# A change to a kernel

A Trainium2 kernel in Tile for eight cores. Each change is traced through the code before it is run; then its result is given, and at the end why.

## The inputs

From the reference program:

~~~python
kernel_name = 'mk_prb_d1_jaxref_r4_c44b06'
~~~

The reference program's inputs, by name, type and shape, before any split over the cores:

~~~text
L0_attn_x: bfloat16 [2, 2048, 256]
L0_attn_W_Q: bfloat16 [16, 64, 256]
L0_attn_b_Q: bfloat16 [16, 64]
L0_attn_W_K: bfloat16 [16, 64, 256]
L0_attn_b_K: bfloat16 [16, 64]
L0_attn_W_V: bfloat16 [16, 64, 256]
L0_attn_b_V: bfloat16 [16, 64]
L0_attn_W_O: bfloat16 [16, 256, 64]
L0_attn_b_O: bfloat16 [256]
L0_ffn_router_weight: bfloat16 [32, 256]
L0_ffn_e_score_correction_bias: bfloat16 [32]
L0_ffn_gate_up_proj: bfloat16 [32, 256, 256]
L0_ffn_down_proj: bfloat16 [32, 256, 128]
L0_ffn_shared_gate: bfloat16 [512, 256]
L0_ffn_shared_up: bfloat16 [512, 256]
L0_ffn_shared_down: bfloat16 [256, 512]
~~~

## The kernel

This version passes the check below.

~~~python
import numpy as np
import ml_dtypes
import concourse.bass as bass
import concourse.tile as tile
from concourse import mybir
from concourse.kernels.custom_comms.mesh import (
    tile_mesh_allgather_device,
    tile_mesh_alltoall_device,
    tile_mesh_reducescatter_device,
)
BF = mybir.dt.bfloat16
F32 = mybir.dt.float32
I32 = mybir.dt.int32
ALU = mybir.AluOpType
ACTF = mybir.ActivationFunctionType
AX = mybir.AxisListType
GROUPS = [list(range(8))]
ROW = 288
ONES2 = float(np.array([0x3F803F80], np.uint32).view(np.float32)[0])
def input_shard_spec():
    heads = ("core_b", "hbm")
    every = ("core_a", "core_b", "hbm")
    return {
        "L0_attn_W_Q": (heads, None, None),
        "L0_attn_W_K": (heads, None, None),
        "L0_attn_W_V": (heads, None, None),
        "L0_attn_b_Q": (heads, None),
        "L0_attn_b_K": (heads, None),
        "L0_ffn_gate_up_proj": (every, None, None),
        "L0_ffn_down_proj": (every, None, None),
    }
def _consts():
    bf = ml_dtypes.bfloat16
    p = np.arange(128)
    ident = np.eye(128)
    same = (p[:, None] // 64) == (p[None, :] // 64)
    tri = (same & (p[:, None] <= p[None, :])).astype(np.float32)
    e = p // 32
    pre = ((e[:, None] == e[None, :]) & (p[:, None] < p[None, :])).astype(np.float32)
    alle = (e[:, None] == e[None, :]).astype(np.float32)
    cbf = np.stack([ident, tri, pre, alle], axis=1).astype(bf)
    j = (p % 32) // 8
    r = p % 8
    base = r * 8 + j * 2
    cf = np.zeros((128, 28), np.float32)
    cf[:, 0] = base
    cf[:, 1] = base + 1
    cf[:, 2] = 4096 + p
    cf[:, 4:20] = (np.arange(16)[None, :] % 4) * 128 + p[:, None]
    for k in range(4):
        cf[:, 20 + k] = e == k
        cf[:, 24 + k] = -1.0 * (e == k)
    return cbf, cf
def kernel(tc: tile.TileContext, ins: dict, outs: list) -> None:
    nc = tc.nc
    out = outs[0]
    x = ins["L0_attn_x"]
    cbf_np, cf_np = _consts()
    cbf_d = nc.inline_tensor(cbf_np, name="cbf_const")
    cf_d = nc.inline_tensor(cf_np, name="cf_const")
    tab_mine = nc.dram_tensor("tab_mine", [512, ROW], BF)
    tab_all = nc.dram_tensor("tab_all", [4096, ROW], BF)
    part_d = nc.dram_tensor("part_d", [4096 + 128, 256], BF)
    rout_d = nc.dram_tensor("rout_d", [512, 256], BF)
    from contextlib import ExitStack
    ctx = ExitStack()
    sb = ctx.enter_context(tc.sbuf_pool(name="sb", bufs=1))
    wk = ctx.enter_context(tc.sbuf_pool(name="wk", bufs=2))
    pp = ctx.enter_context(tc.psum_pool(name="pp", bufs=1))
    ET = mybir.EngineType
    def ps_s():
        return pp.tile([128, 2, 512], F32, name="ps_s", tag="s", bufs=2)
    def ps_st(dt=F32, n=512):
        return pp.tile([128, n], dt, name="ps_st", tag="st", bufs=2)
    def ps_mi(dt=F32, n=512):
        return pp.tile([128, n], dt, name="ps_mi", tag="mi", bufs=1)
    with ctx, nc.allow_non_contiguous_dma(reason="small loads"), tc.manual_schedule(
        engines={ET.PE, ET.Activation, ET.DVE, ET.Pool, ET.SP}
    ):
        def load_T(eng, name, src, rows, cols):
            t = sb.tile([128, cols // 128, rows], BF, name=name)
            eng.dma_start_transpose(out=t[:], in_=src)
            return t
        pid = nc.sync.partition_id()
        xf = x.rearrange("b t d -> (b t) d")
        xt = []
        for c in range(4):
            t = sb.tile([128, 4, 256], BF, name=f"xt{c}")
            nc.sync.dma_start(
                out=t[:],
                in_=xf[bass.ds(pid // 4 * 2048 + c * 512, 512), :].rearrange("(t p) d -> p t d", p=128),
            )
            xt.append(t)
        wkT = load_T(nc.scalar, "wkT", ins["L0_attn_W_K"].rearrange("h k d -> (h k) d"), 256, 256)
        wqT = load_T(nc.scalar, "wqT", ins["L0_attn_W_Q"].rearrange("h k d -> (h k) d"), 256, 256)
        wvT = load_T(nc.scalar, "wvT", ins["L0_attn_W_V"].rearrange("h k d -> (h k) d"), 256, 256)
        cb = sb.tile([128, 4, 128], BF, name="cb")
        nc.gpsimd.dma_start(out=cb[:], in_=cbf_d[:, :, :])
        ident, tri, pre_m, alle = cb[:, 0, :], cb[:, 1, :], cb[:, 2, :], cb[:, 3, :]
        bqk = sb.tile([128, 4], BF, name="bqk")
        nc.gpsimd.dma_start(out=bqk[:, 2:4], in_=ins["L0_attn_b_K"].rearrange("(a h) k -> (h k) a", a=2))
        nc.gpsimd.dma_start(out=bqk[:, 0:2], in_=ins["L0_attn_b_Q"].rearrange("(a h) k -> (h k) a", a=2))
        pidg = nc.gpsimd.partition_id()
        xo = sb.tile([128, 4, 256], BF, name="xo")
        for b in range(2):
            nc.sync.dma_start(
                out=xo[b * 64:(b + 1) * 64, :, :],
                in_=x[b, :, :].rearrange("(j r p) d -> r p j d", r=8, p=64)[bass.ds(pid, 1), :, :, :].rearrange("r p j d -> (r p) j d"),
            )
        cf = sb.tile([128, 28], F32, name="cf")
        nc.sync.dma_start(out=cf[:], in_=cf_d[:, :])
        eb = sb.tile([128, 32], BF, name="eb")
        nc.sync.dma_start(out=eb[:], in_=ins["L0_ffn_e_score_correction_bias"][:].unsqueeze(0).broadcast_to([128, 32]))
        rwT = load_T(nc.sync, "rwT", ins["L0_ffn_router_weight"][:, :], 32, 256)
        wo_n = sb.tile([128, 2, 16, 64], BF, name="wo_n")
        for dt_ in range(2):
            nc.sync.dma_start(
                out=wo_n[:, dt_, :, :],
                in_=ins["L0_attn_W_O"][:, dt_ * 128:(dt_ + 1) * 128, :].rearrange("h d k -> d h k"),
            )
        sgT = load_T(nc.sync, "sgT", ins["L0_ffn_shared_gate"][:, :], 512, 256)
        suT = load_T(nc.sync, "suT", ins["L0_ffn_shared_up"][:, :], 512, 256)
        sdT = load_T(nc.sync, "sdT", ins["L0_ffn_shared_down"][:, :], 256, 512)
        guT = load_T(nc.sync, "guT", ins["L0_ffn_gate_up_proj"].rearrange("e o h -> (e o) h"), 1024, 256)
        dnT = load_T(nc.sync, "dnT", ins["L0_ffn_down_proj"].rearrange("e h i -> (e h) i"), 1024, 128)
        woT = sb.tile([128, 8, 256], BF, name="woT")
        for dt_ in range(2):
            nc.sync.dma_start_transpose(
                out=woT[:, :, dt_ * 128:(dt_ + 1) * 128],
                in_=wo_n[:, dt_, :, :].rearrange("p h k -> p (h k)"),
            )
        bv = sb.tile([128, 8], BF, name="bv")
        nc.sync.dma_start(out=bv[:], in_=ins["L0_attn_b_V"].rearrange("(a h) k -> (h k) a", a=8))
        bo = sb.tile([128, 256], BF, name="bo")
        nc.sync.dma_start(out=bo[:], in_=ins["L0_attn_b_O"][:].unsqueeze(0).broadcast_to([128, 256]))
        wz = sb.tile([128, 512], BF, name="wz")
        nc.gpsimd.memset(wz[:], 0.0)
        def warm_pe(n, w=512):
            for _ in range(n):
                ps = ps_s()
                for k in range(2):
                    nc.tensor.matmul(out=ps[:, k, 0:w], lhsT=wz[:, 0:128], rhs=wz[:, 0:w], start=True, stop=True)
        warm_pe(10)
        QA = [sb.tile([128, 2048], BF, name=f"QA{h}") for h in range(4)]
        KA = [sb.tile([128, 2048], BF, name=f"KA{h}") for h in range(4)]
        V = sb.tile([128, 16, 4, 65], BF, name="V")
        for h in range(4):
            lo = (1 - h % 2) * 64
            nc.vector.memset(QA[h][lo:lo + 64, :].bitcast(F32), 0.0)
            nc.gpsimd.memset(KA[h][lo:lo + 64, :].bitcast(F32), ONES2)
        mcols = [sb.tile([128, 128], BF, name=f"mcol{k}") for k in range(6)]
        for t in mcols:
            nc.gpsimd.memset(t[:], 0.0)
        nc.gpsimd.memset(V[:, :, :, 64:65], 1.0)
        zt = sb.tile([128, 256], BF, name="zt")
        nc.gpsimd.memset(zt[:], 0.0)
        nc.sync.dma_start(
            out=part_d[:, :].rearrange("(n p) c -> p n c", p=128),
            in_=zt[:].unsqueeze(1).broadcast_to([128, 33, 256]),
        )
        iota5 = sb.tile([128, 512], F32, name="iota5")
        nc.gpsimd.iota(iota5[:], [[1, 512]], base=0, channel_multiplier=0, allow_small_or_imprecise_dtypes=True)
        warm = sb.tile([128, 1], F32, name="warm")
        nc.vector.memset(warm[:], 1.0)
        eps = sb.tile([128, 1], F32, name="eps")
        nc.vector.memset(eps[:], 1e-5)
        nc.scalar.activation(out=warm[:], in_=warm[:], func=ACTF.Sqrt)
        bqf = sb.tile([128, 4], F32, name="bqf")
        bq8 = sb.tile([128, 2], F32, name="bq8")
        nc.gpsimd.tensor_copy(out=bqf[:], in_=bqk[:])
        nc.gpsimd.tensor_scalar(out=bq8[:], in0=bqf[:, 0:2], scalar1=0.125, scalar2=None, op0=ALU.mult)
        def ln_stats(src, nm):
            st = wk.tile([128, 4, 6], F32, name=f"st_{nm}", tag="lnst")
            mv = sb.tile([128, 4, 2], F32, name=f"mv_{nm}")
            for i in range(4):
                nc.vector.bn_stats(out=st[:, i, :], in_=src[:, i, :])
            for i in range(4):
                nc.vector.bn_aggr(out=mv[:, i, :], in_=st[:, i, :])
            rs = sb.tile([128, 4], F32, name=f"rs_{nm}")
            nc.scalar.activation(out=rs[:], in_=mv[:, :, 1], func=ACTF.Sqrt, bias=eps[:, 0:1])
            return mv, rs
        xnT = [sb.tile([128, 2, 512], BF, name=f"xnT{c}") for c in range(4)]
        def ln_chunk(c, mv, rs):
            nc.vector.reciprocal(out=rs[:], in_=rs[:])
            xn = wk.tile([128, 4, 256], BF, name="xn")
            for i in (3, 0, 1, 2):
                (nc.gpsimd if i == 3 else nc.vector).tensor_scalar(
                    out=xn[:, i, :], in0=xt[c][:, i, :], scalar1=mv[:, i, 0:1], scalar2=rs[:, i:i + 1],
                    op0=ALU.subtract, op1=ALU.mult,
                )
            pt = ps_st(BF, 1024)
            for dt_ in range(2):
                for i in range(4):
                    nc.tensor.transpose(
                        out=pt[:, dt_ * 512 + i * 128: dt_ * 512 + (i + 1) * 128],
                        in_=xn[:, i, dt_ * 128:(dt_ + 1) * 128], identity=ident,
                    )
            return pt
        def kq_mm(ps, wT, c, pr):
            for dt_ in range(2):
                nc.tensor.matmul(
                    out=ps, lhsT=wT[:, dt_, pr * 128:(pr + 1) * 128], rhs=xnT[c][:, dt_, :],
                    start=dt_ == 0, stop=dt_ == 1,
                )
        def k_evac(ps, c, pr):
            for par in range(2):
                rows = slice(par * 64, par * 64 + 64)
                nc.scalar.activation(
                    out=KA[2 * pr + par][rows, c * 512:(c + 1) * 512], in_=ps[rows], func=ACTF.Identity,
                    bias=bqf[rows, 2 + pr:3 + pr], scale=1.0,
                )
        def q_evac(ps, c, pr):
            for par in range(2):
                rows = slice(par * 64, par * 64 + 64)
                nc.scalar.activation(
                    out=QA[2 * pr + par][rows, c * 512:(c + 1) * 512], in_=ps[rows], func=ACTF.Identity,
                    bias=bq8[rows, pr:pr + 1], scale=0.125,
                )
        def k_pair(c, pr):
            ps = ps_mi()
            kq_mm(ps[:], wkT, c, pr)
            k_evac(ps[:], c, pr)
        def q_pair(c, pr):
            ps = ps_mi()
            kq_mm(ps[:], wqT, c, pr)
            q_evac(ps[:], c, pr)
        def v_half(c, hf, ps):
            for k in range(2):
                i = hf * 2 + k
                for dt_ in range(2):
                    nc.tensor.matmul(
                        out=ps[:, k * 256:(k + 1) * 256], lhsT=xnT[c][:, dt_, i * 128:(i + 1) * 128],
                        rhs=wvT[:, dt_, :], start=dt_ == 0, stop=dt_ == 1,
                    )
            nc.scalar.activation(
                out=V[:, c * 4 + hf * 2:c * 4 + hf * 2 + 2, :, 0:64],
                in_=ps.rearrange("p (t h k) -> p t h k", t=2, h=4), func=ACTF.Copy,
            )
        stages = [(c, pr) for c in range(4) for pr in range(2)]
        items = [(s, qt) for s in range(8) for qt in range(4)]
        NI = len(items)
        mxs = {}
        def unit(t, kc):
            s, qt = items[t]
            c, pr = stages[s]
            q0 = c * 512 + qt * 128
            if kc == 0:
                mxs[t] = wk.tile([128, 2, 4], F32, name="mx", bufs=6)
            ps = ps_s()
            for k in range(2):
                h = 2 * pr + (1 - k)
                rows = slice((1 - k) * 64, (1 - k) * 64 + 64)
                nc.tensor.matmul(
                    out=ps[:, k, :], lhsT=QA[h][rows, q0:q0 + 128], rhs=KA[h][rows, kc * 512:(kc + 1) * 512],
                    start=True, stop=True,
                )
            nc.vector.tensor_reduce(out=mxs[t][:, :, kc], in_=ps[:], axis=AX.X, op=ALU.max)
        def fin_max(t):
            s, qt = items[t]
            c, pr = stages[s]
            q0 = c * 512 + qt * 128
            mc = mcols[t % 6]
            nc.vector.tensor_reduce(
                out=mc[:].rearrange("p (a b) -> p a b", a=2)[:, :, 0], in_=mxs[t][:], axis=AX.X, op=ALU.max, negate=True)
        def fin_pe(t):
            s, qt = items[t]
            c, pr = stages[s]
            q0 = c * 512 + qt * 128
            pt = ps_mi(BF, 128)
            nc.tensor.transpose(out=pt[:], in_=mcols[t % 6][:], identity=ident)
            nc.scalar.activation(out=QA[2 * pr][64:65, q0:q0 + 128], in_=pt[64:65, :], func=ACTF.Copy)
            nc.scalar.activation(out=QA[2 * pr + 1][0:1, q0:q0 + 128], in_=pt[0:1, :], func=ACTF.Copy)
        sts = {}
        avs = {}
        pts = {}
        Ons = {}
        def st_step(g):
            t, k = divmod(g, 8)
            s, qt = items[t]
            c, pr = stages[s]
            h = 2 * pr + k // 4
            q0 = c * 512 + qt * 128
            ps = ps_st()
            for m in range(4):
                kt = (k % 4) * 4 + m
                nc.tensor.matmul(
                    out=ps[:, m * 128:(m + 1) * 128], lhsT=KA[h][:, kt * 128:(kt + 1) * 128],
                    rhs=QA[h][:, q0:q0 + 128], start=True, stop=True,
                )
            pt = wk.tile([128, 512], BF, name="pt", bufs=12)
            nc.scalar.activation(out=pt[:], in_=ps[:], func=ACTF.Exp)
            pts[g] = pt
        def av_step(g):
            t, k = divmod(g, 8)
            s, qt = items[t]
            c, pr = stages[s]
            par = k // 4
            h = 2 * pr + par
            if k == 0:
                avs[t] = pp.tile([128, 2, 65], F32, name="av", tag="av", bufs=1)
            av = avs[t]
            pt = pts.pop(g)
            for m in range(4):
                kt = (k % 4) * 4 + m
                nc.tensor.matmul(
                    out=av[:, par, :], lhsT=pt[:, m * 128:(m + 1) * 128], rhs=V[:, kt, h, :],
                    start=k == 0 and m == 0, stop=k == 7 and m == 3, skip_group_check=True,
                )
        a2a_src = [sb.tile([128, 8, 64], BF, name=f"a2s{s}") for s in range(8)]
        a2a_dst = [sb.tile([128, 8, 64], BF, name=f"a2d{s}") for s in range(8)]
        def av_fin(t):
            s, qt = items[t]
            avc = wk.tile([128, 2, 65], F32, name="avc")
            nc.scalar.activation(out=avc[:], in_=avs.pop(t)[:], func=ACTF.Copy)
            rl = wk.tile([128, 2], F32, name="rl")
            nc.vector.reciprocal(out=rl[:], in_=avc[:, :, 64])
            if qt == 0:
                Ons[s] = wk.tile([128, 4, 2, 64], BF, name="On")
            nc.gpsimd.tensor_tensor(
                out=Ons[s][:, qt, :, :], in0=avc[:, :, 0:64],
                in1=rl[:].unsqueeze(2).broadcast_to([128, 2, 64]), op=ALU.mult,
            )
        def a2a(s):
            pt = ps_mi(BF, 512)
            On = Ons.pop(s)
            for qt in range(4):
                nc.tensor.transpose(
                    out=pt[:, qt * 128:(qt + 1) * 128], in_=On[:, qt, :, :].rearrange("p a b -> p (a b)"), identity=ident)
            nc.scalar.activation(out=a2a_src[s][:].rearrange("p r t -> p (r t)"), in_=pt[:], func=ACTF.Copy)
            tile_mesh_alltoall_device(tc, a2a_dst[s][:], a2a_src[s][:], replica_groups=GROUPS)
        xnf = sb.tile([128, 4, 256], F32, name="xnf")
        tab = sb.tile([128, 4, ROW], BF, name="tab")
        xlo = sb.tile([128, 4, 256], BF, name="xlo")
        xoT = sb.tile([128, 2, 512], BF, name="xoT")
        xlT = sb.tile([128, 2, 512], BF, name="xlT")
        mr = sb.tile([128, 8, 16], BF, name="mr")
        pre = sb.tile([128, 4, 256], F32, name="pre")
        def own_ln():
            mv, rs = stat
            nc.vector.reciprocal(out=rs[:], in_=rs[:])
            for i in range(4):
                nc.vector.tensor_scalar(
                    out=xnf[:, i, :], in0=xo[:, i, :], scalar1=mv[:, i, 0:1], scalar2=rs[:, i:i + 1],
                    op0=ALU.subtract, op1=ALU.mult,
                )
            nc.gpsimd.tensor_copy(out=tab[:, :, 0:256], in_=xnf[:])
            nc.gpsimd.tensor_tensor(out=xlo[:], in0=xnf[:], in1=tab[:, :, 0:256], op=ALU.subtract)
        def own_T(src, dst):
            pt = ps_mi(BF, 1024)
            for dt_ in range(2):
                for i in range(4):
                    nc.tensor.transpose(
                        out=pt[:, dt_ * 512 + i * 128: dt_ * 512 + (i + 1) * 128],
                        in_=src[:, i, dt_ * 128:(dt_ + 1) * 128], identity=ident,
                    )
            nc.vector.tensor_copy(out=dst[:].rearrange("p a t -> p (a t)"), in_=pt[:])
        def router():
            plg = ps_mi(F32, 128)
            for i in range(4):
                n = 0
                for src in (xoT, xlT):
                    for dt_ in range(2):
                        nc.tensor.matmul(
                            out=plg[:, i * 32:(i + 1) * 32], lhsT=src[:, dt_, i * 128:(i + 1) * 128],
                            rhs=rwT[:, dt_, :], start=n == 0, stop=n == 3,
                        )
                        n += 1
            sc = sb.tile([128, 4, 32], F32, name="sc")
            nc.scalar.activation(out=sc[:].rearrange("p a b -> p (a b)"), in_=plg[:], func=ACTF.Exp, scale=-1.0)
            nc.vector.tensor_scalar(out=sc[:], in0=sc[:], scalar1=1.0, scalar2=None, op0=ALU.add)
            nc.vector.reciprocal(out=sc[:], in_=sc[:])
            scb = sb.tile([128, 4, 32], F32, name="scb")
            nc.vector.tensor_tensor(out=scb[:], in0=sc[:], in1=eb[:].unsqueeze(1).broadcast_to([128, 4, 32]), op=ALU.add)
            mx8 = sb.tile([128, 4, 8], F32, name="mx8")
            for i in range(4):
                nc.vector.max(out=mx8[:, i, :], in_=scb[:, i, :])
            msk = sb.tile([128, 4, 32], F32, name="msk")
            nc.vector.tensor_tensor(out=msk[:], in0=scb[:], in1=mx8[:, :, 7:8].broadcast_to([128, 4, 32]), op=ALU.is_ge)
            mk = sb.tile([128, 8, 4, 4], BF, name="mk")
            nc.vector.tensor_copy(out=mk[:], in_=msk[:].rearrange("p j (s e) -> p s j e", s=8))
            wt = sb.tile([128, 4, 32], F32, name="wt")
            nc.vector.tensor_tensor(out=wt[:], in0=sc[:], in1=msk[:], op=ALU.mult)
            wsum = sb.tile([128, 4], F32, name="wsum")
            nc.vector.tensor_reduce(out=wsum[:], in_=wt[:], axis=AX.X, op=ALU.add)
            nc.vector.tensor_scalar(out=wsum[:], in0=wsum[:], scalar1=1e-20, scalar2=None, op0=ALU.add)
            nc.vector.reciprocal(out=wsum[:], in_=wsum[:])
            nc.vector.tensor_scalar(out=wsum[:], in0=wsum[:], scalar1=2.5, scalar2=None, op0=ALU.mult)
            nc.vector.tensor_tensor(out=tab[:, :, 256:288], in0=wt[:], in1=wsum[:].unsqueeze(2).broadcast_to([128, 4, 32]), op=ALU.mult)
            tile_mesh_alltoall_device(tc, mr[:], mk[:].rearrange("p s j e -> p s (j e)"), replica_groups=GROUPS)
            nc.sync.dma_start(out=tab_mine[:, :].rearrange("(j p) f -> p j f", p=128), in_=tab[:])
            tile_mesh_allgather_device(tc, tab_all[:, :], tab_mine[:, :], replica_groups=GROUPS)
        hs = sb.tile([128, 4, 512], BF, name="hs")
        xb = sb.tile([128, 4, 256], F32, name="xb")
        sh = {}
        def sh_bias():
            bias_o = sb.tile([128, 256], F32, name="bias_o")
            bvb = sb.tile([128, 8, 128], BF, name="bvb")
            nc.gpsimd.tensor_copy(out=bvb[:], in_=bv[:].unsqueeze(2).broadcast_to([128, 8, 128]))
            ps = ps_mi(F32, 256)
            for k in range(8):
                nc.tensor.matmul(out=ps[:], lhsT=bvb[:, k, :], rhs=woT[:, k, :], start=k == 0, stop=k == 7)
            nc.vector.tensor_tensor(out=bias_o[:], in0=ps[:], in1=bo[:], op=ALU.add)
            nc.gpsimd.tensor_tensor(out=xb[:], in0=xo[:], in1=bias_o[:].unsqueeze(1).broadcast_to([128, 4, 256]), op=ALU.add)
        def sh_gate(si):
            pg = ps_mi()
            for dt_ in range(2):
                nc.tensor.matmul(out=pg[:], lhsT=sgT[:, dt_, si * 128:(si + 1) * 128], rhs=xoT[:, dt_, :], start=dt_ == 0, stop=dt_ == 1)
            th = wk.tile([128, 512], BF, name="th2")
            nc.scalar.activation(out=th[:], in_=pg[:], func=ACTF.Tanh, scale=0.5)
            a = wk.tile([128, 512], BF, name="sa", tag="eg2")
            nc.vector.scalar_tensor_tensor(out=a[:], in0=th[:], scalar=1.0, in1=pg[:], op0=ALU.add, op1=ALU.mult)
            sh[si] = a
        def sh_up(si):
            pu = ps_mi()
            for dt_ in range(2):
                nc.tensor.matmul(out=pu[:], lhsT=suT[:, dt_, si * 128:(si + 1) * 128], rhs=xoT[:, dt_, :], start=dt_ == 0, stop=dt_ == 1)
            nc.vector.tensor_tensor(out=hs[:, si, :], in0=sh.pop(si)[:], in1=pu[:], op=ALU.mult)
        def sh_down(i2):
            py = ps_mi()
            for k in range(2):
                i = i2 * 2 + k
                for si in range(4):
                    nc.tensor.matmul(out=py[:, k * 256:(k + 1) * 256], lhsT=hs[:, si, i * 128:(i + 1) * 128], rhs=sdT[:, si, :], start=si == 0, stop=si == 3)
            nc.vector.scalar_tensor_tensor(
                out=pre[:, i2 * 2:i2 * 2 + 2, :].rearrange("p a b -> p (a b)"), in0=py[:], scalar=0.5,
                in1=xb[:, i2 * 2:i2 * 2 + 2, :].rearrange("p a b -> p (a b)"), op0=ALU.mult, op1=ALU.add)
        idx_g = sb.tile([128, 16], I32, name="idx_g")
        idx_s = sb.tile([128, 16], I32, name="idx_s")
        ext = sb.tile([128, 2, 68], BF, name="ext")
        cnt = sb.tile([128, 2], BF, name="cnt")
        lsb = sb.tile([128, 128], BF, name="lsb")
        ge = sb.tile([128, 2, 2, 512], BF, name="ge")
        exm = sb.tile([128, 2, 4, 2, 68], BF, name="exm")
        r16 = sb.tile([128, 16, 68], F32, name="r16")
        def pos1():
            mperm = sb.tile([128, 4, 4, 8], BF, name="mperm")
            nc.vector.tensor_copy(out=mperm[:], in_=mr[:].rearrange("p r (j e) -> p e j r", e=4))
            pl = ps_mi(F32, 128)
            nc.tensor.matmul(out=pl[:], lhsT=tri, rhs=mperm[:].rearrange("p e j r -> p (e j r)"), start=True, stop=True)
            nc.vector.tensor_copy(out=lsb[:], in_=pl[:])
        def pos2():
            plt = ps_mi(BF, 128)
            nc.tensor.transpose(out=plt[:], in_=lsb[:], identity=ident)
            nc.vector.tensor_copy(out=ext[:, :, 0:64], in_=plt[:].rearrange("p (b t) -> p b t", b=2))
            nc.vector.tensor_copy(out=cnt[:], in_=ext[:, :, 63])
        def pos3():
            pT = ps_mi(F32, 4)
            nc.tensor.matmul(out=pT[:, 0:2], lhsT=pre_m, rhs=cnt[:], start=True, stop=True)
            nc.tensor.matmul(out=pT[:, 2:3], lhsT=alle, rhs=cnt[:, 0:1], start=True, stop=True)
            ts = sb.tile([128, 4], F32, name="ts")
            nc.vector.tensor_copy(out=ts[:, 0:3], in_=pT[:, 0:3])
            nc.vector.tensor_tensor(out=ts[:, 1:2], in0=ts[:, 1:2], in1=ts[:, 2:3], op=ALU.add)
            te = sb.tile([128, 2], F32, name="te")
            nc.vector.tensor_tensor(out=te[:], in0=ts[:, 0:2], in1=cnt[:], op=ALU.add)
            tse = sb.tile([128, 2, 2], F32, name="tse")
            nc.vector.tensor_scalar(out=tse[:, 0, :], in0=ts[:, 0:2], scalar1=512.0, scalar2=None, op0=ALU.min)
            nc.vector.tensor_scalar(out=tse[:, 1, :], in0=te[:], scalar1=512.0, scalar2=None, op0=ALU.min)
            nc.vector.tensor_copy(out=ext[:, :, 64], in_=tse[:, 0, :])
            nc.vector.tensor_tensor(out=ext[:, :, 65], in0=tse[:, 0, :], in1=ext[:, :, 64], op=ALU.subtract)
            nc.vector.tensor_copy(out=ext[:, :, 66], in_=cf[:, 0:2])
            nc.vector.memset(ext[:, :, 67:68], 1.0)
            for a in range(2):
                for b in range(2):
                    nc.vector.tensor_scalar(out=ge[:, a, b, :], in0=iota5[:], scalar1=tse[:, a, b:b + 1], scalar2=None, op0=ALU.is_ge)
        def pos4():
            for a in range(2):
                nc.vector.tensor_tensor(
                    out=exm[:, a, :, :, :].rearrange("p e b f -> p e (b f)"),
                    in0=ext[:].rearrange("p b f -> p (b f)").unsqueeze(1).broadcast_to([128, 4, 136]),
                    in1=cf[:, 20 + 4 * a:24 + 4 * a].unsqueeze(2).broadcast_to([128, 4, 136]), op=ALU.mult)
        def pos5(e):
            pr = ps_mi(F32, 272)
            for k in range(4):
                n = 0
                for a in range(2):
                    for b in range(2):
                        nc.tensor.matmul(
                            out=pr[:, k * 68:(k + 1) * 68], lhsT=ge[:, a, b, k * 128:(k + 1) * 128], rhs=exm[:, a, e, b, :],
                            start=n == 0, stop=n == 3,
                        )
                        n += 1
            nc.vector.tensor_copy(out=r16[:, e * 4:(e + 1) * 4, :].rearrange("p a b -> p (a b)"), in_=pr[:])
        def pos6():
            cl = sb.tile([128, 16], F32, name="cl")
            nc.vector.tensor_tensor(out=cl[:], in0=cf[:, 4:20], in1=r16[:, :, 64], op=ALU.subtract)
            nc.vector.tensor_tensor(out=cl[:], in0=cl[:], in1=r16[:, :, 65], op=ALU.subtract)
            cmp = sb.tile([128, 16, 64], BF, name="cmp")
            nc.vector.tensor_tensor(out=cmp[:], in0=r16[:, :, 0:64], in1=cl[:].unsqueeze(2).broadcast_to([128, 16, 64]), op=ALU.is_le)
            tok = sb.tile([128, 16], F32, name="tok")
            nc.vector.tensor_reduce(out=tok[:], in_=cmp[:], axis=AX.X, op=ALU.add)
            nc.vector.scalar_tensor_tensor(out=tok[:], in0=r16[:, :, 66], scalar=64.0, in1=tok[:], op0=ALU.mult, op1=ALU.add)
            nc.vector.tensor_tensor(out=tok[:], in0=tok[:], in1=r16[:, :, 67], op=ALU.mult)
            nc.vector.tensor_copy(out=idx_g[:], in_=tok[:])
            inv = sb.tile([128, 16], F32, name="inv")
            nc.vector.tensor_scalar(out=inv[:], in0=r16[:, :, 67], scalar1=-1.0, scalar2=1.0, op0=ALU.mult, op1=ALU.add)
            nc.vector.scalar_tensor_tensor(out=tok[:], in0=inv[:], scalar=cf[:, 2:3], in1=tok[:], op0=ALU.mult, op1=ALU.add)
            nc.vector.tensor_copy(out=idx_s[:], in_=tok[:])
        xes, wss, egs, eus = {}, {}, {}, {}
        def ex_gather(e):
            xe = wk.tile([128, 4, ROW], BF, name="xe")
            for k in range(4):
                ct = e * 4 + k
                nc.gpsimd.indirect_dma_start(
                    out=xe[:, k, :], out_offset=None, in_=tab_all[:, :],
                    in_offset=bass.IndirectOffsetOnAxis(ap=idx_g[:, ct:ct + 1].bitcast(mybir.dt.uint32), axis=0),
                )
            xes[e] = xe
        def ex_T(e):
            xe = xes[e]
            ws = wk.tile([128, 4], F32, name="ws")
            nc.gpsimd.tensor_scalar(
                out=ws[:].unsqueeze(2), in0=xe[:, :, bass.ds(256 + pidg * 4 + e, 1)], scalar1=0.5, scalar2=None, op0=ALU.mult,
            )
            wss[e] = ws
            xeT = wk.tile([128, 2, 512], BF, name="xeT")
            pt = ps_mi(BF, 1024)
            for dt_ in range(2):
                for k in range(4):
                    nc.tensor.transpose(
                        out=pt[:, dt_ * 512 + k * 128: dt_ * 512 + (k + 1) * 128],
                        in_=xe[:, k, dt_ * 128:(dt_ + 1) * 128], identity=ident,
                    )
            nc.vector.tensor_copy(out=xeT[:].rearrange("p a t -> p (a t)"), in_=pt[:])
            xes[e] = xeT
        def ex_gate(e):
            xeT = xes[e]
            pg = ps_mi()
            for dt_ in range(2):
                nc.tensor.matmul(out=pg[:], lhsT=guT[:, dt_, e * 256:e * 256 + 128], rhs=xeT[:, dt_, :], start=dt_ == 0, stop=dt_ == 1)
            g = wk.tile([128, 512], BF, name="eg2")
            nc.vector.tensor_scalar(out=g[:], in0=pg[:], scalar1=7.0, scalar2=None, op0=ALU.min)
            th = wk.tile([128, 512], BF, name="th2")
            nc.scalar.activation(out=th[:], in_=g[:], func=ACTF.Tanh, scale=0.5)
            egs[e] = (g, th)
        def ex_up(e):
            xeT = xes.pop(e)
            pu = ps_mi()
            for dt_ in range(2):
                nc.tensor.matmul(out=pu[:], lhsT=guT[:, dt_, e * 256 + 128:e * 256 + 256], rhs=xeT[:, dt_, :], start=dt_ == 0, stop=dt_ == 1)
            u = wk.tile([128, 512], BF, name="eu")
            nc.vector.tensor_scalar(out=u[:], in0=pu[:], scalar1=7.0, scalar2=-7.0, op0=ALU.min, op1=ALU.max)
            g, th = egs.pop(e)
            nc.vector.tensor_tensor(out=u[:], in0=u[:], in1=g[:], op=ALU.mult)
            hh = wk.tile([128, 512], BF, name="hh")
            nc.vector.scalar_tensor_tensor(out=hh[:], in0=th[:], scalar=1.0, in1=u[:], op0=ALU.add, op1=ALU.mult)
            eus[e] = hh
        def ex_down(e, k2):
            hh = eus[e]
            py = ps_mi()
            for k in range(2):
                kk = k2 * 2 + k
                nc.tensor.matmul(out=py[:, k * 256:(k + 1) * 256], lhsT=hh[:, kk * 128:(kk + 1) * 128], rhs=dnT[:, 0, e * 256:(e + 1) * 256], start=True, stop=True)
            for k in range(2):
                kk = k2 * 2 + k
                yw = wk.tile([128, 256], BF, name="yw", bufs=6)
                nc.scalar.activation(out=yw[:], in_=py[:, k * 256:(k + 1) * 256], func=ACTF.Copy, scale=wss[e][:, kk:kk + 1])
                ct = e * 4 + kk
                nc.gpsimd.indirect_dma_start(
                    out=part_d[:, :], out_offset=bass.IndirectOffsetOnAxis(ap=idx_s[:, ct:ct + 1].bitcast(mybir.dt.uint32), axis=0),
                    in_=yw[:], in_offset=None, compute_op=ALU.add,
                )
        rt = sb.tile([128, 4, 256], BF, name="rt")
        def routed_rs():
            tile_mesh_reducescatter_device(
                tc, rout_d[:, :], part_d[0:4096, :], "R (S n) c -> S n c", replica_groups=GROUPS,
            )
            nc.sync.dma_start(out=rt[:], in_=rout_d[:, :].rearrange("(j p) c -> p j c", p=128))
        def routed_add():
            nc.gpsimd.tensor_tensor(out=pre[:], in0=pre[:], in1=rt[:], op=ALU.add)
        def out_part(s):
            c, pr = stages[s]
            ps = ps_mi(F32, 256)
            for n in range(4):
                for b in range(2):
                    nc.tensor.matmul(
                        out=ps[b * 64:(b + 1) * 64, :], lhsT=a2a_dst[s][:, b * 4 + n, :],
                        rhs=woT[:, n * 2 + pr, :], start=n == 0, stop=n == 3,
                    )
            if pr == 0:
                nc.vector.tensor_tensor(out=pre[:, c, :], in0=ps[:], in1=pre[:, c, :], op=ALU.add)
                return
            fin = wk.tile([128, 256], BF, name="fin")
            nc.vector.tensor_tensor(out=fin[:], in0=ps[:], in1=pre[:, c, :], op=ALU.add)
            ev = wk.tile([128, 8, 256], BF, name="ev")
            tile_mesh_allgather_device(tc, ev[:], fin[:], "R p f -> S p R f", replica_groups=GROUPS)
            for b in range(2):
                (nc.sync if b else nc.scalar if c == 3 else nc.sync).dma_start(
                    out=out[b, c * 512:(c + 1) * 512, :].rearrange("(r p) d -> p r d", p=64),
                    in_=ev[b * 64:(b + 1) * 64, :, :],
                )
        bg = []
        bg += [(0, own_ln), (1, lambda: own_T(tab, xoT)), (1, lambda: own_T(xlo, xlT)), (1, router)]
        bg += [(2, lambda: q_pair(1, 0)), (2, lambda: q_pair(1, 1)), (2, sh_bias)]
        for si in range(4):
            bg += [(3, lambda si=si: sh_gate(si)), (3, lambda si=si: sh_up(si))]
        bg += [(3, lambda: sh_down(0)), (3, lambda: sh_down(1))]
        bg += [(4, lambda c=c, pr=pr: q_pair(c, pr)) for c in (2, 3) for pr in range(2)]
        bg += [(8, pos1), (8, pos2), (8, pos3), (8, pos4)]
        bg += [(9, lambda e=e: pos5(e)) for e in range(4)]
        bg += [(9, pos6), (9, lambda: ex_gather(0)), (9, lambda: ex_gather(1))]
        for e in range(4):
            t0 = 12 + 2 * e
            bg += [(t0, lambda e=e: ex_T(e)), (t0, lambda e=e: ex_gate(e)), (t0, lambda e=e: ex_up(e))]
            if e + 2 < 4:
                bg += [(t0, lambda e=e: ex_gather(e + 2))]
            bg += [(t0, lambda e=e: ex_down(e, 0)), (t0, lambda e=e: ex_down(e, 1))]
        bg += [(23, routed_rs)]
        bg += [(26, lambda: out_part(0)), (26, lambda: out_part(2)), (26, lambda: out_part(4)), (28, routed_add),
               (28, lambda: out_part(1)), (29, lambda: out_part(3)), (29, lambda: out_part(5)), (31, lambda: out_part(6))]
        bgq = list(bg)
        def xT_copy(c, pt):
            nc.vector.tensor_copy(out=xnT[c][:].rearrange("p a t -> p (a t)"), in_=pt[:])
        alt = [0]
        def ps_alt():
            alt[0] ^= 1
            return ps_mi() if alt[0] else pp.tile([128, 512], F32, name="ps_av", tag="av", bufs=1)
        def kq(which, c, pr):
            ps = ps_alt()
            kq_mm(ps[:], wkT if which == "k" else wqT, c, pr)
            (k_evac if which == "k" else q_evac)(ps[:], c, pr)
        st0 = ln_stats(xt[0], "c0")
        st1 = ln_stats(xt[1], "c1")
        T0 = ln_chunk(0, *st0)
        warm_pe(2)
        st2 = ln_stats(xt[2], "c2")
        xT_copy(0, T0)
        kq("k", 0, 0)
        kq("q", 0, 0)
        T1 = ln_chunk(1, *st1)
        warm_pe(2)
        st3 = ln_stats(xt[3], "c3")
        xT_copy(1, T1)
        kq("k", 1, 0)
        warm_pe(2)
        T2 = ln_chunk(2, *st2)
        xT_copy(2, T2)
        kq("k", 2, 0)
        warm_pe(2)
        T3 = ln_chunk(3, *st3)
        stat = ln_stats(xo, "o")
        xT_copy(3, T3)
        kq("k", 3, 0)
        units = [(t, kc) for t in range(NI) for kc in range(4)]
        units[0:8] = [(0, 0), (0, 1), (0, 2), (1, 0), (1, 1), (0, 3), (1, 2), (1, 3)]
        un = 0
        def emit_units(n):
            nonlocal un
            while un < min(n, len(units)):
                unit(*units[un])
                t_ = units[un][0]
                un += 1
                if sum(1 for u in units[:un] if u[0] == t_) == 4:
                    fin_max(t_)
        nc.scalar.activation(out=warm[:], in_=warm[:], func=ACTF.Exp)
        emit_units(8)
        alt[0] = 0
        fin_pe(0)
        G = NI * 8
        st_step(0)
        early = [lambda c=c, hf=hf: v_half(c, hf, ps_mi()[:]) for c in range(4) for hf in range(2)]
        early += [lambda: q_pair(0, 1)] + [lambda c=c: k_pair(c, 1) for c in range(4)]
        ga = 0
        for g in range(G + 1):
            lag = 1 if g >= 16 else (10 if g < 9 else 17 - g)
            while ga < g and (g - ga >= lag):
                av_step(ga)
                ga += 1
                if ga % 8 == 0:
                    av_fin(ga // 8 - 1)
            if g + 1 < G:
                st_step(g + 1)
            if g == G:
                break
            t, k = divmod(g, 8)
            if t == 0:
                emit_units(8 + k)
            elif k % 2 == 1:
                emit_units(4 * (t + 3) + (k - 1) // 2)
            if early and k != 4:
                early.pop(0)()
            if k == 4 and t + 1 < NI:
                fin_pe(t + 1)
            if k == 2 and t % 4 == 0 and t > 0:
                a2a(t // 4 - 1)
            elif k in (0, 2, 6) and not early and bgq and bgq[0][0] <= t:
                bgq.pop(0)[1]()
        assert un == len(units), un
        while bgq:
            bgq.pop(0)[1]()
        a2a(7)
        out_part(7)
~~~

## The check

Each version is built for the chip and then run in the instruction-level simulator with its race detector on. The run must end, and the outputs must be finite and agree with the reference within bounds. A version can fail by a data race, a semaphore race, a deadlock, NaN or inf, wrong values, a read of memory that it has not written, or a refusal by the build. The simulator fills memory that was never written with NaN and refuses most reads of bytes that still belong to an earlier tile. Tile gives a tile its slot at its first write; tiles of one tag take their slots in the order in which the code first writes them, while other ready work may be reordered; a deadlock over slots is found when the kernel is built. The race detector takes semaphore waits and drains, with what follows from them, as order. Queue order serves between TensorE's matmuls and transposes, except in the row-tile case below; on another engine it does not order a compute instruction's write after an earlier compute instruction's read, whatever the distance. It also counts as data races, when nothing orders them, two engines on one PSUM bank and 32-partition quadrant, reads included; two matmuls from different row tiles of one tiling mode into one bank and quadrant; and two Pool instructions in which different Q7 cores both read or both write the same 16 partitions, the cores being counted from each operand's start partition. A wait on an engine's compute instruction covers its earlier compute instructions. Most reads of SBUF or PSUM bytes last written under another tensor's name are refused, padding included.

## Change 1, to the kernel above

~~~diff
--- before.py
+++ after.py
@@ -673,9 +673,10 @@
                 break
             t, k = divmod(g, 8)
             if t == 0:
-                emit_units(8 + k)
-            elif k % 2 == 1:
-                emit_units(4 * (t + 3) + (k - 1) // 2)
+                if k % 2 == 1:
+                    emit_units(8 + k + 1)
+            elif k % 4 == 3:
+                emit_units(16 if early else 4 * (t + 3) + (k + 1) // 2)
             if early and k != 4:
                 early.pop(0)()
             if k == 4 and t + 1 < NI:
~~~

### Trace

1. The diff, in order:
   - Hunk 1, first part: for `t == 0`, `emit_units(8 + k)` on every k becomes `emit_units(8 + k + 1)` on odd k.
   - Hunk 1, second part: for `t >= 1`, `k % 2 == 1` becomes `k % 4 == 3`, and the target becomes `16 if early else 4 * (t + 3) + (k + 1) // 2`.
   - Touched through `unit` and `fin_max`: PSUM tag `s` (2 slots of two banks), tag `mx` (6 slots), `mcols[t % 6]`, and reads of `QA` and `KA`. No new operand, shape, name or tile size appears.

2. Counts for t=0. `emit_units(8)` has run before the loop, so `un` is 8. Odd k=1,3,5,7 gives 10, 12, 14, 16: two units each. Units 8 to 15 are items 2 and 3, stage 0, heads 0 and 1. They read `KA[0]`, `KA[1]` over all four chunks and `QA[0]`, `QA[1]` columns 256 to 511. `kq("k", 0..3, 0)` and `kq("q", 0, 0)` wrote these before the loop, so every operand has its writer traced.

3. Does any unit of stage 1 come before its projection? Unit 16 is (4, 0), reading `QA[2]`, `QA[3]` chunk 0 and `KA[2]`, `KA[3]`. `early` has 8 + 1 + 4 = 13 entries, popped on k != 4. In t=0 seven go. In t=1, k=0 pops the last `v_half`, k=1 `q_pair(0, 1)`, k=2 and k=3 `k_pair(0, 1)` and `k_pair(1, 1)`, k=5 and k=6 the last two. The emit stands before the pop in a trip. At t=1, k=3 three entries remain, so the target is 16 and nothing is emitted. At t=1, k=7 `early` is empty and the target is 16 + 4 = 20: units 16 to 19 follow all four `k_pair` calls. The guard is what keeps (4, 2) and (4, 3) after their keys.

4. Do later stages find their queries? At t=2 the targets are 22 and 24; by the end of trip t item t+3 is complete.
   - The background queue starts at t=1, k=6 with `own_ln`, unchanged. t=2 takes both `own_T` and `router`; t=3 takes `q_pair(1, 0)` and `q_pair(1, 1)`.
   - Item 8 first appears at t=5, k=3 (target 34, units 32 and 33), two trips later.
   - After `sh_bias`, ten shared-expert jobs fill t=4 to t=7, k=2, with the t=4, k=2 slot lost to `a2a`. `q_pair(2, 0)` lands at t=7, k=6 and `q_pair(3, 1)` at t=9, k=0. Item 16 is at t=13 and item 28 at t=25, both later.

5. Is the row maximum ready for `fin_pe(t + 1)` at k=4? `fin_max(0)` and `fin_max(1)` precede the loop; `fin_max(2)` comes at t=0, k=3 and `fin_max(3)` at t=0, k=7. `fin_max(4)` comes at t=1, k=7, while `fin_pe(4)` is at t=3, k=4. In general `fin_max(t + 3)` at the end of trip t stands ahead of `fin_pe(t + 3)` in trip t+2.

6. Could `mcols` be overwritten early? At the end of trip t, slot (t+3) % 6 is written; its former item t-3 was transposed at trip t-4. Even the fastest stretch, item 3 at t=0, uses a fresh slot. Tile tracks this write after read.

7. Can two adjacent units block on slots? Each takes one of two `s` slots, freed by its own `tensor_reduce`. The reduce of the earlier unit is issued before the PE needs a third slot. At most one `mx` tile is open beyond the initial interleave of items 0 and 1, against 6 slots. No cycle forms.

8. Could back-to-back units put two row tiles in one bank? k=0 uses rows 64 to 127 into the first bank, k=1 uses rows 0 to 63 into the second. Consecutive units are in different slots, and slot reuse keeps the row tile per bank and follows the DVE read. The Trainium skill's PSUM page says different row tiles may not share a bank at one time; here none do.

9. Termination: at t=28, k=7 the target is 4·31 + 4 = 128, so `un` reaches `len(units)` and the assert holds. Item 31 is complete then, before `fin_pe(31)` at t=30.

10. Weighing: no fault was reached. The riskiest new access is the burst of units 16 to 19 at t=1, k=7 reading `KA[2]` and `KA[3]`; `16 if early` closes it. The forecast is that the version passes with the same arithmetic in a shifted issue order.

Verdict before the run: it passes the check (chance of passing: 95 in 100).

### Result

The version passed the check.

## Why change 1 passed

A near version read memory that it had not written, or went out of bounds:

~~~text
concourse.bass_interp.WorkerFailure: Worker process crashed during simulation: 1 (exit code 1), 2 (exit code 1), 3 (exit code 1), 4 (exit code 1), 5 (exit code 1), 6 (exit code 1), 7 (exit code 1), 8 (exit code 1)
Worker 1 raised RuntimeError: Attempt to read data for sbuf tensor KA3_196 (id: 36) accessed memory that's uninitialized
(The other workers' errors are in this exception's `raised`, and on stderr.)
~~~

From that version to this one:

~~~diff
--- before.py
+++ after.py
@@ -677,5 +677,5 @@
                     emit_units(8 + k + 1)
             elif k % 4 == 3:
-                emit_units(4 * (t + 3) + (k + 1) // 2)
+                emit_units(16 if early else 4 * (t + 3) + (k + 1) // 2)
             if early and k != 4:
                 early.pop(0)()
~~~

Nothing breaks. The place nearest to breaking is the first use of stage 1's keys. Within a trip `emit_units` stands before `early.pop(0)()`. `early` holds 13 entries; seven are popped in t=0 and three more in t=1 at k=0, 1 and 2. So at t=1, k=3 `k_pair(0, 1)` has been emitted and `k_pair(1, 1)` has not.

The near version emits up to 4·4 + 2 = 18 there: units 16 and 17, (4, 0) and (4, 1). Unit (4, 1) first takes h = 3 and reads `KA[3]` rows 64 to 127, columns 512 to 1023. The memset covers only rows 0 to 63 of `KA[3]`, and those keys come from `k_evac` in `k_pair(1, 1)`, popped later in the same trip. The message names `KA3_196` as uninitialized, and by this count (4, 1) is the only unit that reads bytes of `KA[3]` before the code that writes them: (4, 0) reads columns 0 to 511, which `k_pair(0, 1)` has filled.

`16 if early` emits nothing at that trip. At k=7 `early` is empty, the target is 20, and units 16 to 19 follow every `k_pair`. The original kernel reached (4, 1) only at k=5, after the pop at k=3. The deciding rule comes from code and message: a read must be emitted after the write that fills it.

On a chip. No chip run of this version is shown, and a pass in the simulator leaves that open.

The trace in hindsight. Step 3 decided it, by counting `early` against the emit before the pop. One phrase in it is false: "The guard is what keeps (4, 2) and (4, 3) after their keys". Without the guard t=1, k=3 emits (4, 0) and (4, 1), and (4, 1) is the unit ahead of its keys; (4, 2) and (4, 3) would come at k=7, after all four `k_pair` calls. The other counts hold when redone: query projections, `fin_max` before `fin_pe`, and 128 units at t=28, k=7. The pass settles, for the simulator, the doubts over slots and row tiles in steps 6 to 8. No step rested on left-out lines.

To carry over. When a change batches work that was spread over loop trips, find the trip where the earliest moved read now stands and count which producers have been popped by then, including whether the pop comes before or after the read within that trip.
